# A change to a kernel

A Trainium2 kernel in raw Bass. Each change is traced through the code before it is run; then its result is given, and at the end why.

## The inputs

From the reference program:

~~~python
kernel_name = 'mk_xattn_seq_d2_seqx_r8_9a1179'
~~~

The reference program's inputs, by name, type and shape:

~~~text
x: float32 [4, 256, 256]
ctx_1024: float32 [4, 1601, 128]
mask_BxS2_bk0: bool [4, 1601]
L0_xattn_ln_q_g: float32 [256]
L0_xattn_ln_q_b: float32 [256]
L0_xattn_Wq: float32 [256, 1024]
L0_xattn_Wkv: float32 [128, 2048]
L0_xattn_Wo: float32 [1024, 256]
L0_xattn_attn_gate: float32 [1]
L0_xattn_ln_ff_g: float32 [256]
L0_xattn_ln_ff_b: float32 [256]
L0_xattn_W1: float32 [256, 1024]
L0_xattn_W2: float32 [1024, 256]
L0_xattn_ff_gate: float32 [1]
L1_xattn_W_mem: float32 [256, 128]
L1_xattn_W_gate: float32 [256, 512]
L1_xattn_b_gate: float32 [256]
L1_xattn_norm_w: float32 [256]
~~~

## The kernel

This version passes the check below. Parts that the changes do not touch are left out, as marked.

~~~python
import concourse.bass as bass
from concourse import mybir
from contextlib import ExitStack
F32 = mybir.dt.float32
F32R = mybir.dt.float32r
U8 = mybir.dt.uint8
ACT = mybir.ActivationFunctionType
ALU = mybir.AluOpType
AX = mybir.AxisListType
P = 128
BIG = 2.0 ** 100
RECIPROCAL_PARTS = 4
PAIRS = 8
KEY_GROUPS = 7
# ... lines 15 to 23 stand in the diff
def items(words):
    return [(w[0],) + tuple(int(n) for n in w.split(".")[1:]) for w in words.split()]
def row_phase(j):
    out = [("M", j + 1, 0), ("S", j, 0), ("M", j + 1, 1)]
    for g in range(1, KEY_GROUPS):
        out += [("M", j + 1, g + 1), ("S", j, g)]
    return out
def full_phase(j):
    units = range(4) if j % 2 == 0 else range(4, KEY_GROUPS)
    n = j // 2 + 1
    out = [("N", j + 1)] + items(FULL_EXTRAS.get(j, ""))
    for c in range(4):
        out += [("K", j + 2, c), ("L", j + 2, c), ("E", j - 1, c)]
        if c < len(units):
            out.append(("V", n, units[c]))
    return out + [("F", j - 1), ("R", j + 1)]
def column_phase(j):
    return [("U", j)] + items(COLUMN_EXTRAS.get(j, "")) + [("A", j), ("D", j)]
def body_order():
# ... lines 43 to 52 stand in the diff
def cross_attention_kernel(nc, x, media, media_mask, ln_q_g, ln_q_b, Wq, Wkv, Wo, attn_gate,
                           ln_ff_g, ln_ff_b, W1, W2, ff_gate, W_mem, W_gate, b_gate, norm_w, out):
    BATCH, TOK, DIM = x.shape
    KEYS, MED = media.shape[1:]
    INNER = Wq.shape[1]
    FF = W1.shape[1]
    HD = 64
    QT = TOK // P
    DT = DIM // P
    FT = FF // P
    KT = -(-KEYS // P)
    TAIL = KEYS - (KT - 1) * P
    GROUPS = -(-KT // 2)
    KPAD = KEYS + KEYS % 2
    assert QT == 2 and DT == 2 and MED == P and TOK == 256 and KT % 2 == 1
    CHUNKS = [(0, 402), (402, 802), (802, 1202), (1202, KPAD)]
    NCH = len(CHUNKS)
    REAL_CHUNKS = [(c0, min(c1, KEYS)) for c0, c1 in CHUNKS]
    LN_EPS, RMS_EPS = 1e-5, 1e-6
    Q_SCALE = HD ** -0.5
# ... lines 73 to 78 stand in the diff
    FIRST = first_order(BODY)
    LAST = [k for i in BODY if i[1] < AHEAD[i[0]] for k in [i] + items(LAST_EXTRAS.get(i, ""))]
    assert sorted(FIRST) == sorted(i for i in BODY if i[1] >= AHEAD[i[0]])
    USES_BANK = "TWGKVRAOM"
    def side_banks():
        table, n = {}, 0
        for item in BODY:
            if item[0] == "M":
                n += n % 2
            if item[0] in USES_BANK:
                table[item] = n % ABANKS
# ... lines 90 to 98 stand in the diff
        return (item[0], item[1] - AHEAD[item[0]]) + item[2:]
    def in_score_sets(order, item):
        return order is FIRST and item[0] == "M" and item[1] == PAIRS
    def occupants(order, held):
        table, held = {}, dict(held)
        for item in order:
            if item[0] in USES_BANK and not in_score_sets(order, item):
                table[item] = [held[k] for k in banks_of(order, item) if k in held]
                for k in banks_of(order, item):
                    held[k] = item
        return table, held
    IN_FIRST, held = occupants(FIRST, {})
    held = {k: back(i) for k, i in held.items()}
    IN_BODY, held_after = occupants(BODY, held)
    assert held == {k: back(i) for k, i in held_after.items()}
    IN_LAST, _ = occupants(LAST, held)
    x_v = x.rearrange("b (t p) d -> b p t d", p=P)
    out_v = out.rearrange("b (t p) d -> b p t d", p=P)
    media_full = media[:, 0:(KT - 1) * P, :].rearrange("b (t p) e -> b p t e", p=P)
    media_tail = media[:, (KT - 1) * P:KEYS, :]
    LANES = 2
    assert BATCH % LANES == 0
    with ExitStack() as ctx:
# ... lines 122 to 126 left out
        def sem(name):
            return ctx.enter_context(nc.semaphore(name))
# ... lines 129 to 138 left out
        nat0 = sb("nat0", [P, KT, MED])
        wk_hi, wk_lo = ph("wk_hi", [P, INNER], F32R), ph("wk_lo", [P, INNER], F32R)
        wv_hi, wv_lo = ph("wv_hi", [P, INNER], F32R), ph("wv_lo", [P, INNER], F32R)
        mt_hi, mt_lo = ph("mt_hi", [MED, KPAD], F32R), ph("mt_lo", [MED, KPAD], F32R)
        mt = ph("mt", [MED, KEYS])
        wq = ph("wq", [P, DT, INNER])
        mask8 = ph("mask8", [P, BATCH, KEYS], U8)
# ... lines 146 to 148 left out
        inv8 = ph("inv8", [P, KEYS], U8)
        msum = ph("msum", [P, 6])
        part = ph("part", [P, TUNITS])
        unread = ph("unread", [P, KEYS])
# ... lines 153 to 159 left out
        raw_kv = ring[:, 0:2, :, :, :].rearrange("p g h i q -> p (g h i q)")
# ... lines 161 to 188 left out
        pts = lanes("t_pt", [P, KT, TOK])
# ... lines 190 to 202 left out
        psum = ctx.enter_context(nc.psum_tensor("psum", [P, 4096], F32))
        score_set = [psum[:, 1024 * i:1024 * (i + 1)] for i in range(2)]
        aux = [psum[:, 512 * i:512 * (i + 1)] for i in range(4, 8)]
# ... lines 206 to 208 left out
        assert BANK["A", 6] == 0 and BANK["A", 7] == BANK["R", 7] == 3 and BANK["O", 0] == 2
        turn_psum = [score_set[1][:, 0:512], score_set[1][:, 512:1024], aux[0], aux[1]]
        gate_psum, wmt_psum = score_set[0], aux[3][:, 256:512]
        first_hidden = psum[:, 2560:3584]
        ff2_psum = [aux[2], aux[3], aux[2], aux[3]]
        x2t_bank = [aux[0], aux[0], lane_bank[0][0], lane_bank[1][0]]
        gm_bank = [aux[1], aux[1], lane_bank[0][0], lane_bank[1][0]]
        PIECES = [(0, 1024), (1024, 1536), (1536, KEYS)]
        PER = {"media_in": 32,
               "t_full": TUNITS, "w_full": 1, "g_full": PAIRS // 2, "k_full": NCH * PAIRS, "v_full": GROUPS * PAIRS // 2,
               "m_full": 2 * SCORE_STEPS * PAIRS, "r_full": PAIRS, "s_full": 2 * GROUPS * PAIRS, "ad_full": PAIRS,
               "o_full": 1,
               "k_hi": NCH * PAIRS, "v_in": GROUPS * PAIRS // 2, "q_hi": PAIRS // 2, "zt_in": 1, "nm_in": PAIRS,
               "p_ready": GROUPS * PAIRS, "od_in": PAIRS, "mt_hi": NCH, "part_in": TUNITS,
# ... lines 223 to 232 stand in the diff
        S = {n: sem("s_" + n) for n in NAMES}
        S.update({(n, lane): sem(f"s_{n}_{lane}") for n in LANE_NAMES for lane in range(LANES)})
        TAIL_STEPS = 3 * LANES
        ROUNDS = BATCH // LANES
        def need(eng, name, it, per, k):
            if it * per + k > 0:
                eng.wait_ge(S[name], it * per + k)
        def upto(eng, name, b, k):
            if b * PER[name] + k > 0:
                eng.wait_ge(S[name], b * PER[name] + k)
        def emptied(eng, b, item):
            kind, n = item[0], item[1]
            if kind == "K":
                upto(eng, "k_lo", b, n * NCH + item[2] + 1)
            elif kind == "V":
                upto(eng, "v_in", b, n * GROUPS + item[2] + 1)
            elif kind == "M":
                upto(eng, "m_max", b, n * SCORE_STEPS + item[2] + 1)
            elif kind == "T":
                upto(eng, "mt_in", b, n * TUNITS + item[2] + 1)
            elif kind == "R":
# ... lines 254 to 256 left out
            elif kind == "W":
                upto(eng, "zt_in", b, n + 1)
            elif kind == "G":
                upto(eng, "q_lo", b, n + 1)
            elif kind == "O":
                upto(eng, "x1_ready", b, n + 1)
        def split_mm(dst, parts):
            for n, (a, m) in enumerate(parts):
                mm = nc.tensor.matmul(dst, a, m, start=(n == 0), stop=(n == len(parts) - 1))
            return mm
        def hidden_psum(i, half):
            return first_hidden if (i, half) == (0, 0) else score_set[0] if half else score_set[1]
        def rows_of(t):
            return P if t < KT - 1 else TAIL
        def turned(u):
            return u * TURN * P, min((u + 1) * TURN * P, KEYS)
        block = ctx.enter_context(nc.Block())
# ... lines 274 to 284 stand in the diff
                sp.dma_start(mask8[:, i, :], media_mask[i:i + 1, :].broadcast_to([P, KEYS])).then_inc(S["x_in"], 16)
            for dst, src in (
                (gates[:, 0:1], attn_gate.rearrange("(a n) -> a n", a=1).broadcast_to([P, 1])),
                (gates[:, 1:2], ff_gate.rearrange("(a n) -> a n", a=1).broadcast_to([P, 1])),
            ):
                sp.dma_start(dst, src).then_inc(S["weights_in"], 16)
            for b in range(BATCH - 1):
                upto(sp, "t_full", b, TUNITS)
                sp.dma_start(nat0[:, 0:KT - 1, :], media_full[b + 1, :, :, :]).then_inc(S["media_in"], 16)
                sp.dma_start(nat0[0:TAIL, KT - 1, :], media_tail[b + 1, :, :]).then_inc(S["media_in"], 16)
            upto(sp, "t_full", BATCH - 1, TUNITS)
            upto(sp, "g_full", BATCH - 1, PAIRS // 2)
            upto(sp, "k_full", BATCH - 1, PAIRS * NCH)
            upto(sp, "v_full", BATCH - 1, PAIRS // 2 * GROUPS)
# ... lines 299 to 302 left out
            ):
                sp.dma_start(dst, src).then_inc(S["gate_weights_in"], 16)
# ... lines 305 to 308 left out
            ):
                sp.dma_start(dst, src).then_inc(S["late_weights_in"], 16)
            def store(it):
                for lane in range(LANES):
                    for t in range(QT):
                        need(sp, ("out_ready", lane), it, QT, t + 1)
                        sp.dma_start(out_v[it * LANES + lane, :, t, :], ress[lane][:, t, :])\
                            .then_inc(S["out_stored", lane], 16)
            for it in range(ROUNDS):
                for lane in range(LANES):
                    need(sp, ("u_psum", lane), it, 1, 0)
                    sp.dma_start(nats[lane][:, 0:KT - 1, :], media_full[it * LANES + lane, :, :, :])\
                        .then_inc(S["media_in", lane], 16)
                    sp.dma_start(nats[lane][0:TAIL, KT - 1, :], media_tail[it * LANES + lane, :, :])\
                        .then_inc(S["media_in", lane], 16)
# ... lines 324 to 326 left out
            for lane in range(LANES):
                sp.wait_ge(S["out_stored", lane], 16 * QT * ROUNDS)
        @block.gpsimd
        def _(pool):
            nc.gpsimd.memset(ident[:, :], 0.0).then_inc(S["identity"], 1)
            pool.wait_ge(S["identity"], 1)
            nc.gpsimd.affine_select(out=ident[:, :], in_=ident[:, :], compare_op=ALU.not_equal, fill=1.0,
                                    base=0, pattern=[[-1, P]], channel_multiplier=1).then_inc(S["identity"], 1)
            nc.gpsimd.memset(mhalf[:, :, :], -0.5).then_inc(S["identity"], 1)
            pool.wait_ge(S["identity"], 3)
            def reciprocal_root(lane, done):
                nc.gpsimd.tensor_tensor(rstd[:, lane, :], var[:, lane, :], mhalf[:, 0, :], ALU.pow).then_inc(S[done], 1)
            def sums(b, next_batch):
                for j in range(PAIRS):
# ... lines 341 to 348 left out
                        nc.gpsimd.tensor_tensor(acc[:, :, :, :], acc[:, :, :, :], ring[:, g, :, :, :], ALU.add)\
                            .then_inc(S["acc_done"], 1)
                    if next_batch and j == 3:
                        upto(pool, "var_ready", b, 2)
                        reciprocal_root(0, "rstd_ready")
                    if not next_batch and j == 4:
                        pool.wait_ge(S["ff_var"], BATCH - 1)
                        nc.gpsimd.tensor_tensor(rstd[:, 0:BATCH - 1, :], var[:, 0:BATCH - 1, :], mhalf[:, 0:BATCH - 1, :],
# ... lines 357 to 368 stand in the diff
            sums(BATCH - 1, False)
            pool.wait_ge(S["ff_var"], BATCH)
            reciprocal_root(BATCH - 1, "ff_rstd")
            for it in range(ROUNDS):
                for lane in range(LANES):
                    need(pool, ("ssq_ready", lane), it, 1, 1)
                    reciprocal_root(lane, ("rms_ready", lane))
        @block.scalar
        def _(act):
            def turned_in(i):
                act.wait_ge(S["ff_turned"], i + 1)
# ... lines 380 to 382 left out
                last.then_inc(S["ff_zt"], 1)
            def gelu(i, half):
                act.wait_ge(S["ff_hidden"], 2 * i + half + 1)
                if half == 0 and i >= LANES:
                    act.wait_ge(S["ff_out"], i - LANES + 1)
                nc.scalar.activation(gts[i % LANES][:, 4 * half:4 * half + 4, :],
                                     hidden_psum(i, half).rearrange("p (c q) -> p c q", c=4), ACT.Gelu)\
                    .then_inc(S["ff_gelu"], 1)
            def x2_turned(i):
                act.wait_ge(S["x2t_psum"], i + 1)
                nc.scalar.copy(zts[i][:, :, :], x2t_bank[i].rearrange("p (t q) -> p t q", t=DT))\
                    .then_inc(S["x2t_ready"], 1)
            def memory_hi(i):
                act.wait_ge(S["gm_psum"], i + 1)
                nc.scalar.activation(gms_hi[i % LANES][:, :], gm_bank[i][:, 0:TOK], ACT.Copy, scale=L1_SCALE)\
                    .then_inc(S["gm_hi_ready"], 1)
# ... lines 399 to 403 left out
            def softmax(it, lane, t):
                need(act, ("l1_max", lane), it, QT, t + 1)
                nc.scalar.activation(p1s[lane][:, t, 0:KEYS], lane_psum[lane][:, 0:KEYS], ACT.Exp,
                                     bias=l1max[lane][:, t:t + 1],
                                     accum_out=l1den[lane][:, t:t + 1]).then_inc(S["l1_exp", lane], 1)
            def probabilities_in(it, lane):
                for u in range(0, GROUPS, 2):
                    need(act, ("pt_psum", lane), it, GROUPS, u + 1)
                    r = rows_of(2 * u)
                    w = 2 if 2 * u + 1 < KT else 1
                    nc.scalar.copy(pts[lane][0:r, 2 * u:2 * u + w, :],
                                   lane_bank[lane][u % 4][0:r, 0:w * TOK].rearrange("p (t q) -> p t q", t=w))\
                        .then_inc(S["pt_act", lane], 1)
            def u_in(it, lane):
                need(act, ("u_psum", lane), it, 1, 1)
                nc.scalar.copy(uts[lane][:, :], lane_bank[lane][3][:, 0:TOK]).then_inc(S["u_ready", lane], 1)
            def context_in(it, lane):
                need(act, ("ct_psum", lane), it, 1, 1)
                nc.scalar.copy(cts[lane][:, :, :], lane_bank[lane][2].rearrange("p (t q) -> p t q", t=DT))\
                    .then_inc(S["ct_ready", lane], 1)
            def finish(it, lane):
                for t in range(QT):
                    need(act, ("fused_ready", lane), it, QT, t + 1)
                    nc.scalar.activation(squares[lane][:, t, :], fuseds[lane][:, t, :], ACT.Square,
                                         accum_out=l1sum[lane][:, t:t + 1]).then_inc(S["square_ready", lane], 1)
            def media_hi(it, lane, piece):
                c0, c1 = PIECES[piece]
                need(act, ("media_t_psum", lane), it, len(PIECES), piece + 1)
                nc.scalar.copy(mts_hi[lane][:, c0:c1], lane_psum[lane][:, c0:c1]).then_inc(S["media_hi", lane], 1)
            act.dma_start(xs[:, 0, :, :], x_v[0, :, :, :]).then_inc(S["x0_in"], 16)
            for i, row in enumerate((ln_q_g, ln_q_b, ln_ff_g, ln_ff_b)):
                act.dma_start(normrows[i * DT:(i + 1) * DT, :], row.rearrange("(t p) -> t p", p=P))\
                    .then_inc(S["norms_in"], 16)
            def attention(b, order):
                if order is FIRST:
                    act.wait_ge(S["norms_psum"], 1)
                    nc.scalar.copy(norms[:, :, :], score_set[0][:, 0:4 * DT].rearrange("p (a t) -> p a t", a=4))\
                        .then_inc(S["norms_ready"], 1)
# ... lines 442 to 453 stand in the diff
                    elif kind == "T":
                        c0, c1 = turned(item[2])
                        upto(act, "mt_in", b, n * TUNITS + item[2] + 1)
                        nc.scalar.activation(unread[:, c0:c1], mt[:, c0:c1], ACT.Copy,
                                             accum_out=part[:, item[2]:item[2] + 1]).then_inc(S["part_in"], 1)
                    elif kind == "I":
                        upto(act, "inv_ready", b, n + 1)
                        upto(act, "s_full", b, n * PER["s_full"])
                        r = (slice(32, 64), slice(96, 128))[item[2]]
                        nc.scalar.activation(maskrow[r, 0:KEYS], inv8[r, :], ACT.Copy, scale=-BIG)\
                            .then_inc(S["maskrow_ready"], 1)
                    elif kind == "W":
                        upto(act, "w_full", b, n + 1)
                        for t in range(DT):
                            last = nc.scalar.activation(zt[:, t, :], bank[:, t * TOK:(t + 1) * TOK], ACT.Identity,
                                                        scale=norms[:, 0, t:t + 1], bias=norms[:, 1, t:t + 1])
                        last.then_inc(S["zt_in"], 1)
                    elif kind == "G":
                        upto(act, "g_full", b, n + 1)
                        upto(act, "qs_ready", b, n // (PAIRS // 2) + 1)
                        m = 2 * n % PAIRS
                        nc.scalar.activation(q_hi[:, m:m + 2, :], bank.rearrange("p (a q) -> p a q", a=2),
                                             ACT.Copy, scale=qs[:, 0:1]).then_inc(S["q_hi"], 1)
                    elif kind == "K":
                        c0, c1 = CHUNKS[item[2]]
                        upto(act, "k_full", b, n * NCH + item[2] + 1)
                        nc.scalar.copy(k_hi[:, n % 2, c0:c1], bank[:, 0:c1 - c0]).then_inc(S["k_hi"], 1)
                    elif kind == "V":
# ... lines 482 to 484 left out
                        w = 2 if 2 * u + 1 < KT else 1
                        nc.scalar.copy(v[0:r, n % 2, 2 * u:2 * u + w, :],
                                       bank[0:r, 0:w * 256].rearrange("p (t n) -> p t n", t=w))\
                            .then_inc(S["v_in"], 1)
                    elif kind == "R":
                        upto(act, "r_full", b, n + 1)
                        if order is LAST and n == PAIRS - 1:
                            nc.scalar.copy(wmt[:, :], wmt_psum).then_inc(S["wmt_ready"], 1)
                        nc.scalar.copy(nm[:, :], bank[:, 0:TOK]).then_inc(S["nm_in"], 1)
                    elif kind == "D":
                        upto(act, "ad_full", b, n + 1)
                        upto(act, "ot_ready", b, n)
                        nc.scalar.copy(od[:, :], aux[BANK[("A", n)]]).then_inc(S["od_in"], 1)
                    elif kind == "S":
# ... lines 499 to 504 stand in the diff
                                                 ACT.Exp).then_inc(S["p_ready"], 1)
                        else:
                            nc.scalar.activation(ring[0:TAIL, g, :, 0, :],
                                                 score_set[m % 2].rearrange("p (h i q) -> p h i q", h=2, i=2)
                                                 [0:TAIL, :, 0, :], ACT.Exp).then_inc(S["p_ready"], 1)
                    elif kind == "z":
                        turned_in(n)
                    elif kind == "w":
                        act.wait_ge(S["wg_psum"], 1)
                        nc.scalar.copy(wg[:, :, :], gate_psum.rearrange("p (f n) -> p f n", f=2 * DT))\
                            .then_inc(S["wg_ready"], 1)
                    elif kind == "g":
                        gelu(n, item[2])
            attention(-1, FIRST)
            act.wait_ge(S["weights_in"], 16 * 3)
            nc.scalar.activation(gates[:, :], gates[:, :], ACT.Tanh).then_inc(S["gates_ready"], 1)
# ... lines 521 to 563 left out
        def _(dve):
# ... lines 565 to 570 left out
            nc.vector.memset(mt_lo[:, KEYS:KPAD].bitcast(F32), 0.0).then_inc(S["consts"], 1)
            dve.wait_ge(S["identity"], 3)
            nc.vector.tensor_copy(identr[:, :], ident[:, :]).then_inc(S["consts"], 1)
            dve.wait_ge(S["x0_in"], 16)
            def tail_step(instruction):
                steps[1] += 1
                instruction.then_inc(S["tail_step"], 1)
                dve.wait_ge(S["tail_step"], steps[1])
            def statistics(i):
# ... lines 580 to 586 left out
                nc.vector.tensor_scalar(var[:, i, :], mv[:, i, :, 1], LN_EPS, None, ALU.add).then_inc(S["ff_var"], 1)
            def normalised(i):
                dve.wait_ge(S["ff_rstd"], 2 if i == BATCH - 1 else 1)
# ... lines 590 to 592 left out
                last.then_inc(S["ff_z"], 1)
            def ff_sum(i):
                dve.wait_ge(S["ff_out"], i + 1)
# ... lines 596 to 598 left out
                last.then_inc(S["x2_ready"], 1)
            def memory_lo(i):
                dve.wait_ge(S["gm_hi_ready"], i + 1)
                nc.vector.scalar_tensor_tensor(gms_lo[i % LANES][:, :], gm_bank[i][:, 0:TOK], L1_SCALE,
                                               gms_hi[i % LANES][:, :].bitcast(F32), ALU.mult, ALU.subtract)\
                    .then_inc(S["gm_lo_ready"], 1)
            def media_lo(it, lane, piece):
                c0, c1 = PIECES[piece]
# ... lines 607 to 610 left out
            def maximum(it, lane, t):
# ... lines 612 to 615 left out
                nc.vector.tensor_scalar(l1max[lane][:, t:t + 1], l1top[lane][:, 0:1], l1top[lane][:, 1:2], -1.0,
                                        ALU.max, ALU.mult).then_inc(S["l1_max", lane], 1)
# ... lines 618 to 631 left out
            def fuse(it, lane):
                for t in range(QT):
                    need(dve, ("gate_ready", lane), it, QT, t + 1)
                    tail_step(nc.vector.scalar_tensor_tensor(fuseds[lane][:, t, :], gate_s[lane][:, t, :], 1.0,
                                                             cxs[lane][:, t, :], ALU.add, ALU.mult))
                    nc.vector.scalar_tensor_tensor(fuseds[lane][:, t, :], fuseds[lane][:, t, :], 0.5,
                                                   xs[:, it * LANES + lane, t, :], ALU.mult, ALU.add)\
                        .then_inc(S["fused_ready", lane], 1)
            def mean_square(it, lane):
                need(dve, ("square_ready", lane), it, QT, QT)
                nc.vector.tensor_scalar(var[:, lane, :], l1sum[lane][:, :], 1.0 / DIM, RMS_EPS, ALU.mult, ALU.add)\
                    .then_inc(S["ssq_ready", lane], 1)
            def result(it, lane):
                need(dve, ("rms_ready", lane), it, 1, 1)
                need(dve, ("out_stored", lane), it, 16 * QT, 0)
                for t in range(QT):
                    nc.vector.scalar_tensor_tensor(ress[lane][:, t, :], fuseds[lane][:, t, :],
                                                   rstd[:, lane, t:t + 1], normw[:, :],
                                                   ALU.mult, ALU.mult).then_inc(S["out_ready", lane], 1)
            def attention(b, order):
                steps[0] = 0
                def step(instruction):
                    steps[0] += 1
                    instruction.then_inc(S["attention_step"], 1)
                    upto(dve, "attention_step", b, PER["attention_step"] + steps[0])
                for item in order:
                    kind, n = item[0], item[1]
                    if kind in USES_BANK:
                        bank = aux[bank_of(order, item)]
                    if kind == "X":
                        for t in range(QT):
                            last = nc.vector.bn_stats(stat[:, 0, t, :], xs[:, b + 1, t, :])
                        step(last)
                        nc.vector.memset(var[:, 0, :], 0.0)
                        for t in range(QT):
                            last = nc.vector.bn_aggr(mv[:, 0, t, :], stat[:, 0, t, :])
                        step(last)
                        nc.vector.tensor_scalar(var[:, 0, :], mv[:, 0, :, 1], LN_EPS, None, ALU.add)\
                            .then_inc(S["var_ready"], 1)
                    elif kind == "Z":
                        upto(dve, "rstd_ready", b, 2)
                        for t in range(QT):
                            last = nc.vector.tensor_scalar(z[:, t, :], xs[:, b + 1, t, :], mv[:, 0, t, 0:1],
# ... lines 675 to 699 stand in the diff
                        nc.vector.scalar_tensor_tensor(mt[:, c0:c1], inv8[:, c0:c1], msum[:, 5:6], mt[:, c0:c1],
                                                       ALU.mult, ALU.add).then_inc(S["mt_mixed"], 1)
                    elif kind == "P":
                        c0, c1 = REAL_CHUNKS[item[2]]
# ... lines 704 to 711 stand in the diff
                                                       ALU.mult, ALU.subtract).then_inc(S["q_lo"], 1)
                    elif kind == "L":
                        c0, c1 = CHUNKS[item[2]]
                        upto(dve, "k_hi", b, n * NCH + item[2] + 1)
                        nc.vector.tensor_tensor(k_lo[:, n % 2, c0:c1], aux[bank_of(order, ("K",) + item[1:])][:, 0:c1 - c0],
                                                k_hi[:, n % 2, c0:c1].bitcast(F32), ALU.subtract)\
                            .then_inc(S["k_lo"], 1)
                    elif kind == "M":
                        c, t = divmod(item[2], QT)
                        c0, c1 = CHUNKS[c]
                        upto(dve, "m_full", b, 2 * (n * SCORE_STEPS + item[2] + 1))
                        if in_score_sets(order, item):
                            pair = score_set[item[2] % 2].rearrange("p (h n) -> p h n", h=2)
                        else:
                            pair = aux_pair[BANK[item] // 2]
                        nc.vector.tensor_reduce(mx[:, t, :, c], pair[:, :, 0:min(c1, KEYS) - c0],
                                                axis=AX.X, op=ALU.max).then_inc(S["m_max"], 1)
                    elif kind == "N":
                        upto(dve, "m_max", b, (n + 1) * SCORE_STEPS)
                        nc.vector.tensor_reduce(m4[:, :, :], mx[:, :, :, :], axis=AX.X, op=ALU.max)\
                            .then_inc(S["m4_ready"], 1)
                        upto(dve, "m4_ready", b, n + 1)
                        if order is FIRST:
                            dve.wait_ge(S["consts"], 2)
                        nc.vector.tensor_scalar(negl[:, :, :, 0:HD // 2],
                                                m4[:, :, :].unsqueeze(3).broadcast_to([P, QT, 2, HD // 2]),
                                                -1.0, None, ALU.mult).then_inc(S["negl_ready"], 1)
# ... lines 739 to 772 left out
            dve.wait_ge(S["x_in"], 32 * (BATCH - 1))
            dve.wait_ge(S["gates_ready"], 1)
# ... lines 775 to 788 left out
            for it in range(ROUNDS):
# ... lines 790 to 805 left out
                if it:
                    dve.wait_ge(S["late_weights_in"], 16 * 3)
# ... lines 808 to 822 left out
        def _(pe):
            mm = nc.tensor.matmul
            HEAD_ROWS = (slice(0, HD), slice(HD, P))
            pe.wait_ge(S["identity"], 3)
# ... lines 827 to 832 left out
            def turn_z(i):
                pe.wait_ge(S["ff_z"], i + 1)
# ... lines 835 to 838 left out
                else:
                    pe.wait_ge(S["ff_gelu"], 1)
                transpose_tokens(turn_psum[i], zs[i]).then_inc(S["ff_turned"], 1)
            def turn_gate_weights():
# ... lines 843 to 847 left out
                last.then_inc(S["wg_psum"], 1)
            def hidden(i, half):
                pe.wait_ge(S["ff_zt"], i + 1)
                if (i, half) == (0, 0):
                    pe.wait_ge(S["late_weights_in"], 16 * 3)
# ... lines 853 to 856 left out
                else:
                    pe.wait_ge(S["ff_gelu"], 2 * (i - 1) + half + 1)
# ... lines 859 to 863 left out
                last.then_inc(S["ff_hidden"], 1)
            def ff_out(i):
                if i == 0:
                    pe.wait_ge(S["x1_ready"], BATCH)
                elif i >= 2:
                    pe.wait_ge(S["x2_ready"], i - 1)
                for t in range(QT):
                    for f in range(FT):
                        if t == 0 and f % 4 == 0:
                            pe.wait_ge(S["ff_gelu"], 2 * i + f // 4 + 1)
                        last = mm(ff2_psum[i][:, t * DIM:(t + 1) * DIM], gts[i % LANES][:, f, t * P:(t + 1) * P],
                                  w2[:, f, :], start=(f == 0), stop=(f == FT - 1))
                last.then_inc(S["ff_out"], 1)
            def turn_x2(i):
                pe.wait_ge(S["x2_ready"], i + 1)
                if i == 0:
                    pe.wait_ge(S["ff_zt"], 3)
                elif i == 1:
                    pe.wait_ge(S["x2t_ready"], 1)
                transpose_tokens(x2t_bank[i], xs[:, i, :, :]).then_inc(S["x2t_psum"], 1)
            def turned_memory(i):
                pe.wait_ge(S["x2t_ready"], i + 1)
                if i == 0:
                    pe.wait_ge(S["ff_zt"], BATCH)
                elif i == 1:
                    pe.wait_ge(S["gm_lo_ready"], 1)
                for t in range(DT):
                    last = mm(gm_bank[i][:, 0:TOK], wm[:, t, :], zts[i][:, t, :], start=(t == 0), stop=(t == DT - 1))
                last.then_inc(S["gm_psum"], 1)
# ... lines 893 to 900 left out
            def scores(it, lane, t):
                if t == 0:
                    pe.wait_ge(S["gm_lo_ready"], it * LANES + lane + 1)
# ... lines 904 to 907 left out
                hi, lo = mts_hi[lane], mts_lo[lane]
                for n, c0 in enumerate(range(0, KPAD, 512)):
                    c1 = min(c0 + 512, KPAD)
# ... lines 911 to 931 left out
            def weighted_media(it, lane):
                for t in range(KT):
                    r = rows_of(t)
                    last = mm(lane_bank[lane][3][:, 0:TOK], nats[lane][0:r, t, :], pts[lane][0:r, t, :],
                              start=(t == 0), stop=(t == KT - 1))
# ... lines 937 to 956 left out
            def attention(b, order):
                if order is FIRST:
                    pe.wait_ge(S["norms_in"], 16 * 4)
                    nc.tensor.transpose(score_set[0][:, 0:4 * DT], normrows[:, :], ident[0:4 * DT, 0:4 * DT])\
                        .then_inc(S["norms_psum"], 1)
                held = IN_FIRST if order is FIRST else IN_BODY if order is BODY else IN_LAST
                for item in order:
                    kind, n = item[0], item[1]
                    if kind in USES_BANK:
                        bank = aux[bank_of(order, item)]
# ... lines 967 to 973 stand in the diff
                            last = nc.tensor.transpose(bank[:, i * P:i * P + r], nat0[0:r, t, :], ident[0:r, 0:r])
                        last.then_inc(S["t_full"], 1)
                    elif kind == "W":
# ... lines 977 to 984 stand in the diff
                            for t in range(DT):
                                last = mm(bank[:, i * TOK:(i + 1) * TOK], wq[:, t, c0:c0 + P], zt[:, t, :],
                                          start=(t == 0), stop=(t == DT - 1))
                        last.then_inc(S["g_full"], 1)
                    elif kind == "K":
# ... lines 990 to 995 stand in the diff
                        w = slice(n % PAIRS * P, (n % PAIRS + 1) * P)
                        split_mm(bank[:, 0:c1 - c0], [(wk_hi[:, w], mt_hi[:, c0:c1]), (wk_hi[:, w], mt_lo[:, c0:c1]),
                                                      (wk_lo[:, w], mt_hi[:, c0:c1])]).then_inc(S["k_full"], 1)
                    elif kind == "V":
                        u = item[2]
                        if n == PAIRS // 2:
                            upto(pe, "mt_lo", b, NCH + min(u + 1, NCH))
                            if order is FIRST:
                                pe.wait_ge(S["kv_split"], 2)
                        m = n % (PAIRS // 2)
                        w = slice(m * 256, (m + 1) * 256)
                        for i, t in enumerate(range(2 * u, min(2 * u + 2, KT))):
                            r = rows_of(t)
                            k = slice(t * P, t * P + r)
                            last = split_mm(bank[0:r, i * 256:(i + 1) * 256],
                                            [(mt_hi[:, k], wv_hi[:, w]), (mt_hi[:, k], wv_lo[:, w]),
                                             (mt_lo[:, k], wv_hi[:, w])])
                        last.then_inc(S["v_full"], 1)
                    elif kind == "M":
                        c, t = divmod(item[2], QT)
                        c0, c1 = CHUNKS[c]
                        if t == 0:
                            upto(pe, "k_hi", b, n * NCH + c + 1)
                        if item[2] == 0:
                            upto(pe, "q_hi", b, n // 2 + 1)
                        if in_score_sets(order, item):
# ... lines 1022 to 1024 left out
                        else:
                            pair = aux_pair[BANK[item] // 2]
                        for h, rows in enumerate(HEAD_ROWS):
                            mm(pair[:, h, 0:c1 - c0], q_hi[rows, n % PAIRS, t * P:(t + 1) * P],
                               k_hi[rows, n % 2, c0:c1], start=True, stop=True).then_inc(S["m_full"], 1)
                    elif kind == "R":
                        upto(pe, "negl_ready", b, n + 1)
                        for t in range(QT):
                            last = mm(bank[:, t * P:(t + 1) * P], negl[:, t, :, :].rearrange("p h d -> p (h d)"),
                                      identr[:, :], start=True, stop=True)
                        if order is LAST and n == PAIRS - 1:
                            pe.wait_ge(S["gate_weights_in"], 16 * 3)
# ... lines 1037 to 1039 left out
                    elif kind == "S":
# ... lines 1041 to 1048 left out
                        if order is LAST and n == PAIRS - 1 and g < 2:
                            pe.wait_ge(*((S["wg_ready"], 1) if g else (S["ff_zt"], 2)))
# ... lines 1051 to 1078 left out
                    elif kind == "D":
                        upto(pe, "acc_ready", b, n + 1)
                        bank = aux[BANK[("A", n)]]
# ... lines 1082 to 1085 left out
                    elif kind == "O":
                        if order is LAST:
                            pe.wait_ge(S["ff_gelu"], 1)
# ... lines 1089 to 1101 left out
            pe.wait_ge(S["weights_in"], 16 * 3)
# ... lines 1103 to 1117 left out
            pe.wait_ge(S["ff_gelu"], 2 * BATCH)
            turn_media(0, 0, 0, KT)
            pe.wait_ge(S["x2t_ready"], 2)
            pe.wait_ge(S["gm_lo_ready"], 2)
            turn_media(0, 1, 0, 8)
            ff_out(3)
            pe.wait_ge(S["x2_ready"], 3)
            turn_media(0, 1, 8, KT - 1)
            for it in range(ROUNDS):
                scores(it, 0, 0)
                if it == 0:
                    pe.wait_ge(S["x2_ready"], BATCH)
# ... lines 1130 to 1148 left out
                if it < ROUNDS - 1:
                    pe.wait_ge(S["gm_lo_ready"], LANES * (it + 1) + 1)
                    turn_media(it + 1, 0, 0, 8)
                gate(it, 1)
                if it < ROUNDS - 1:
                    need(pe, ("gate_ready", 0), it, QT, QT)
                    turn_media(it + 1, 0, 8, KT)
                    pe.wait_ge(S["gm_lo_ready"], LANES * (it + 1) + 2)
# ... lines 1157 to 1178 left out
~~~

## The check

Each version is built for the chip and then run in the instruction-level simulator with its race detector on. The run must end, and the outputs must be finite and agree with the reference within bounds. A version can fail by a data race, a semaphore race, a deadlock, NaN or inf, wrong values, a read of memory that it has not written, or a refusal by the build. The simulator fills memory that was never written with NaN and refuses most reads of bytes that still belong to an earlier tile.

## Change 1, to the kernel above

~~~diff
--- before.py
+++ after.py
@@ -15,9 +15,9 @@
 SCORE_STEPS = 8
 AHEAD = {"S": PAIRS, "M": PAIRS, "N": PAIRS, "R": PAIRS, "K": PAIRS, "L": PAIRS, "U": PAIRS, "A": PAIRS, "D": PAIRS, "E": PAIRS,
          "F": PAIRS, "V": PAIRS // 2, "G": PAIRS // 2, "O": 1, "H": 1, "T": 1, "B": 1, "C": 1, "Y": 1, "P": 1, "X": 1, "Z": 1,
-         "W": 1, "I": 1}
-FULL_EXTRAS = {2: "G.3", 3: "T.1.0 T.1.1 T.1.2", 4: "T.1.3 T.1.4", 5: "W.1", 6: "G.4", 7: "G.5", 9: "O.0 H.0 G.6"}
-COLUMN_EXTRAS = {2: "B.1", 3: "X.1", 4: "Z.1 C.1 Y.1.0 Y.1.1 Y.1.2 Y.1.3", 5: "P.1.0 P.1.1 P.1.2 P.1.3", 7: "I.1.0 I.1.1"}
+         "W": 1, "I": 1, "J": 1, "Q": PAIRS // 2}
+FULL_EXTRAS = {2: "G.3 Q.3", 3: "T.1.0 T.1.1 T.1.2", 4: "T.1.3 T.1.4", 5: "W.1", 6: "G.4 Q.4", 7: "G.5 Q.5", 9: "O.0 H.0 G.6 Q.6"}
+COLUMN_EXTRAS = {2: "B.1 J.1", 3: "X.1", 4: "Z.1 C.1 Y.1.0 Y.1.1 Y.1.2 Y.1.3", 5: "P.1.0 P.1.1 P.1.2 P.1.3", 7: "I.1.0 I.1.1"}
 LAST_EXTRAS = {("A", 2): "s.0", ("A", 3): "s.1", ("A", 4): "s.2", ("A", 5): "n.0 n.1 n.2", ("F", 5): "z.0 z.1",
                ("R", 7): "w.0 h.0.0", ("S", 7, 6): "h.0.1 g.0.0 g.0.1", ("A", 7): "h.1.0",
                ("D", 7): "z.2 g.1.0 h.1.1 g.1.1"}
@@ -43,10 +43,10 @@
     return [i for j in range(2, PAIRS + 2) for i in row_phase(j) + full_phase(j) + column_phase(j)]
 def first_order(body):
     ahead = [i for i in body if i[1] >= AHEAD[i[0]]]
-    early = items("""X.1 B.1 I.1.0 T.1.0 T.1.1 Z.1 T.1.2 W.1 T.1.3 T.1.4 C.1 Y.1.0 P.1.0 Y.1.1 P.1.1 Y.1.2 P.1.2 Y.1.3 P.1.3 G.4
-                     K.8.0 K.8.1 K.8.2 K.8.3 M.8.0 M.8.1 L.8.0 M.8.2 M.8.3 L.8.1 L.8.2 L.8.3 I.1.1 V.4.0 M.8.4 V.4.1 M.8.5 V.4.2
-                     M.8.6 V.4.3 M.8.7 V.4.4 N.8 V.4.5 V.4.6 K.9.0 L.9.0 K.9.1 L.9.1 R.8 K.9.2 L.9.2 K.9.3 L.9.3""")
-    behind_scores = items("G.5")
+    early = items("""X.1 B.1 Z.1 T.1.0 T.1.1 T.1.2 T.1.3 W.1 T.1.4 G.4 J.1 C.1 Y.1.0 Y.1.1 P.1.0 K.8.0 Y.1.2 P.1.1 K.8.1 Y.1.3 P.1.2
+                     K.8.2 P.1.3 L.8.0 M.8.0 M.8.1 K.8.3 L.8.1 Q.4 M.8.2 M.8.3 I.1.0 V.4.0 V.4.1 L.8.2 M.8.4 M.8.5 V.4.2 V.4.3
+                     L.8.3 M.8.6 M.8.7 I.1.1 V.4.4 K.9.0 K.9.1 N.8 R.8 L.9.0 L.9.1 K.9.2 L.9.2 K.9.3 L.9.3 V.4.5 S.8.0""")
+    behind_scores = items("V.4.6 G.5 Q.5")
     others = [i for i in ahead if i not in early + behind_scores]
     cut = others.index(("N", PAIRS + 1))
     return early + others[:cut] + behind_scores + others[cut:]
@@ -73,6 +73,7 @@
     L1_SCALE = float(DIM) ** -0.5
     TURN = 3
     TUNITS = -(-KT // TURN)
+    NEAR = 4 * HD
     assert (INNER // (2 * HD), GROUPS, NCH * QT, TUNITS) == (PAIRS, KEY_GROUPS, SCORE_STEPS, 5)
     ABANKS = 4
     BODY = body_order()
@@ -90,9 +91,10 @@
                 n += 2 if item[0] == "M" else 1
         return table
     BANK = side_banks()
-    FIRST_KEYS = (3, 1, 0, 2)
+    FIRST_BANKS = dict(zip(items("T.1.0 T.1.1 T.1.2 T.1.3 W.1 T.1.4 G.4 K.8.0 K.8.1 K.8.2 K.8.3 V.4.5"),
+                           (0, 1, 2, 3, 1, 0, 2, 3, 0, 1, 3, 0)))
     def bank_of(order, item):
-        return FIRST_KEYS[item[2]] if order is FIRST and item[:2] == ("K", PAIRS) else BANK[item]
+        return FIRST_BANKS.get(item, BANK[item]) if order is FIRST else BANK[item]
     def banks_of(order, item):
         return [bank_of(order, item) + i for i in range(2 if item[0] == "M" else 1)]
     def back(item):
@@ -223,10 +225,10 @@
                "k_lo": NCH * PAIRS, "m_max": SCORE_STEPS * PAIRS, "m4_ready": PAIRS, "negl_ready": PAIRS,
                "q_lo": PAIRS // 2, "mt_in": TUNITS, "rec_ready": RECIPROCAL_PARTS * PAIRS, "ot_ready": PAIRS,
                "x1_ready": 1, "mt_mixed": NCH, "mt_lo": NCH, "inv_ready": 1, "qs_ready": 1, "var_ready": 1, "z_ready": 1,
-               "maskrow_ready": 2, "attention_step": 7,
+               "maskrow_ready": 2, "attention_step": 6, "mask_summed": 1,
                "acc_done": (GROUPS - 2) * PAIRS, "acc_folded": PAIRS, "acc_ready": PAIRS, "rstd_ready": 1}
         NAMES = list(PER) + """norms_in norms_psum norms_ready wk_in wv_in wq_in weights_in consts identity kv_hi kv_split
-            gates_ready gate_weights_in wg_psum wg_ready wmt_ready late_weights_in ff_var ff_rstd ff_z ff_turned ff_zt ff_hidden ff_gelu ff_out x2_ready x2t_psum x2t_ready gm_psum gm_hi_ready gm_lo_ready x0_in x_in mask0_in tail_step""".split()
+            gates_ready gate_weights_in wg_psum wg_ready wmt_ready late_weights_in ff_var ff_rstd ff_z ff_turned ff_zt ff_hidden ff_gelu ff_out x2_ready x2t_psum x2t_ready gm_psum gm_hi_ready gm_lo_ready x0_in x_in mask0_in media0_in tail_step""".split()
         LANE_NAMES = """media_in media_t_psum media_hi media_lo pad_ready
             l1_scores l1_max l1_exp pt_psum pt_act pt_dve u_psum u_ready ctx_psum ctx_ready ct_psum ct_ready gate_psum
             gate_ready fused_ready square_ready ssq_ready rms_ready out_ready out_stored""".split()
@@ -274,11 +276,14 @@
         @block.sync
         def _(sp):
             sp.dma_start(mask8[:, 0, :], media_mask[0:1, :].broadcast_to([P, KEYS])).then_inc(S["mask0_in"], 16)
-            sp.dma_start(nat0[:, 0:KT - 1, :], media_full[0, :, :, :]).then_inc(S["media_in"], 16)
+            sp.dma_start(nat0[:, 0:2 * TURN, :], media_full[0, :, 0:2 * TURN, :]).then_inc(S["media0_in"], 16)
+            sp.dma_start(nat0[:, 2 * TURN:KT - 1, :], media_full[0, :, 2 * TURN:KT - 1, :]).then_inc(S["media_in"], 16)
             sp.dma_start(nat0[0:TAIL, KT - 1, :], media_tail[0, :, :]).then_inc(S["media_in"], 16)
-            sp.dma_start(raw_kv[:, 0:INNER], Wkv[:, 0:INNER]).then_inc(S["wk_in"], 16)
-            sp.dma_start(wq[:, :, :], Wq.rearrange("(t p) n -> p t n", p=P)).then_inc(S["wq_in"], 16)
-            sp.dma_start(raw_kv[:, INNER:2 * INNER], Wkv[:, INNER:2 * INNER]).then_inc(S["wv_in"], 16)
+            wq_v = Wq.rearrange("(t p) n -> p t n", p=P)
+            for w in (slice(0, NEAR), slice(NEAR, INNER)):
+                sp.dma_start(raw_kv[:, w], Wkv[:, w]).then_inc(S["wk_in"], 16)
+                sp.dma_start(wq[:, :, w], wq_v[:, :, w]).then_inc(S["wq_in"], 16)
+                sp.dma_start(raw_kv[:, INNER:2 * INNER][:, w], Wkv[:, INNER:2 * INNER][:, w]).then_inc(S["wv_in"], 16)
             sp.dma_start(wo[:, :, :], Wo.rearrange("(t p) n -> p t n", p=P)).then_inc(S["weights_in"], 16)
             for i in range(1, BATCH):
                 sp.dma_start(xs[:, i, :, :], x_v[i, :, :, :]).then_inc(S["x_in"], 16)
@@ -357,12 +362,16 @@
                                                 ALU.pow).then_inc(S["ff_rstd"], 1)
             upto(pool, "var_ready", 0, 1)
             reciprocal_root(0, "rstd_ready")
-            pool.wait_ge(S["wk_in"], 16)
-            nc.gpsimd.tensor_copy(wk_hi[:, :], raw_kv[:, 0:INNER]).then_inc(S["kv_hi"], 1)
-            for i, (lo, hi) in enumerate(((wk_lo, wk_hi), (wv_lo, wv_hi))):
-                pool.wait_ge(S["kv_hi"], i + 1)
-                nc.gpsimd.tensor_tensor(lo[:, :], raw_kv[:, i * INNER:(i + 1) * INNER], hi[:, :].bitcast(F32),
-                                        ALU.subtract).then_inc(S["kv_split"], 1)
+            for n, w in enumerate((slice(0, NEAR), slice(NEAR, INNER))):
+                if n:
+                    pool.wait_ge(S["mt_lo"], NCH)
+                for i, (name, lo, hi) in enumerate((("wk_in", wk_lo, wk_hi), ("wv_in", wv_lo, wv_hi))):
+                    raw = raw_kv[:, i * INNER:(i + 1) * INNER]
+                    pool.wait_ge(S[name], 16 * (n + 1))
+                    nc.gpsimd.tensor_copy(hi[:, w], raw[:, w]).then_inc(S["kv_hi"], 1)
+                    pool.wait_ge(S["kv_hi"], 2 * n + i + 1)
+                    nc.gpsimd.tensor_tensor(lo[:, w], raw[:, w], hi[:, w].bitcast(F32), ALU.subtract)\
+                        .then_inc(S["kv_split"], 1)
             sums(0, True)
             for b in range(1, BATCH - 1):
                 sums(b, True)
@@ -442,12 +451,15 @@
                     act.wait_ge(S["norms_ready"], 1)
                 for item in order:
                     kind, n = item[0], item[1]
-                    if order is FIRST and item == ("I", 1, 1):
-                        act.wait_ge(S["wv_in"], 16)
-                        nc.scalar.copy(wv_hi[:, :], raw_kv[:, INNER:2 * INNER]).then_inc(S["kv_hi"], 1)
                     if kind in USES_BANK:
                         bank = aux[bank_of(order, item)]
-                    if kind == "P":
+                    if kind == "B":
+                        if order is FIRST:
+                            act.wait_ge(S["mask0_in"], 16)
+                        upto(act, "qs_ready", b, n)
+                        nc.scalar.activation(unread[:, :], mask8[:, b + 1, :], ACT.Copy, accum_out=msum[:, 0:1])\
+                            .then_inc(S["mask_summed"], 1)
+                    elif kind == "P":
                         c0, c1 = REAL_CHUNKS[item[2]]
                         upto(act, "mt_mixed", b, NCH * n + item[2] + 1)
                         nc.scalar.copy(mt_hi[:, c0:c1], mt[:, c0:c1]).then_inc(S["mt_hi"], 1)
@@ -499,6 +511,8 @@
                         g = item[2]
                         m = n * GROUPS + g
                         upto(act, "s_full", b, 2 * (m + 1))
+                        if order is FIRST and item == ("S", PAIRS, 0):
+                            act.wait_ge(S["kv_split"], 4)
                         if g < GROUPS - 1:
                             nc.scalar.activation(ring[:, g, :, :, :],
                                                  score_set[m % 2].rearrange("p (h i q) -> p h i q", h=2, i=2),
@@ -675,25 +689,24 @@
                                                            rstd[:, 0, t:t + 1], ALU.subtract, ALU.mult)
                         last.then_inc(S["z_ready"], 1)
                     elif kind == "B":
-                        if order is FIRST:
-                            dve.wait_ge(S["mask0_in"], 16)
-                        step(nc.vector.reduce_sum(msum[:, 0:1], mask8[:, b + 1, :], axis=AX.X))
+                        upto(dve, "mask_summed", b, n + 1)
                         nc.vector.tensor_scalar(msum[:, 1:2], msum[:, 0:1], 0.5, None, ALU.is_le)
                         step(nc.vector.tensor_scalar(msum[:, 2:3], msum[:, 0:1], 1.0, None, ALU.max))
                         nc.vector.tensor_scalar(qs[:, :], msum[:, 1:2], -Q_SCALE, Q_SCALE, ALU.mult, ALU.add)\
                             .then_inc(S["qs_ready"], 1)
                         step(nc.vector.reciprocal(msum[:, 3:4], msum[:, 2:3]))
+                    elif kind == "J":
                         nc.vector.tensor_scalar(inv8[:, :], mask8[:, b + 1, :], msum[:, 1:2], 0.5, ALU.max, ALU.is_lt)\
                             .then_inc(S["inv_ready"], 1)
                     elif kind == "T":
                         c0, c1 = turned(item[2])
                         upto(dve, "t_full", b, n * TUNITS + item[2] + 1)
-                        upto(dve, "inv_ready", b, n + 1)
-                        nc.vector.scalar_tensor_tensor(mt[:, c0:c1], inv8[:, c0:c1], 0.5, bank[:, 0:c1 - c0],
-                                                       ALU.is_lt, ALU.mult).then_inc(S["mt_in"], 1)
+                        nc.vector.scalar_tensor_tensor(mt[:, c0:c1], mask8[:, b + 1, c0:c1], msum[:, 1:2],
+                                                       bank[:, 0:c1 - c0], ALU.max, ALU.mult).then_inc(S["mt_in"], 1)
                     elif kind == "C":
                         upto(dve, "part_in", b, (n + 1) * TUNITS)
                         step(nc.vector.reduce_sum(msum[:, 4:5], part[:, :], axis=AX.X))
+                        upto(dve, "inv_ready", b, n + 1)
                         step(nc.vector.tensor_scalar(msum[:, 5:6], msum[:, 4:5], msum[:, 3:4], None, ALU.mult))
                     elif kind == "Y":
                         c0, c1 = REAL_CHUNKS[item[2]]
@@ -704,8 +717,9 @@
                         upto(dve, "mt_hi", b, NCH * n + item[2] + 1)
                         nc.vector.tensor_tensor(mt_lo[:, c0:c1], mt[:, c0:c1], mt_hi[:, c0:c1].bitcast(F32),
                                                 ALU.subtract).then_inc(S["mt_lo"], 1)
-                    elif kind == "G":
+                    elif kind == "Q":
                         upto(dve, "q_hi", b, n + 1)
+                        bank = aux[bank_of(order, ("G", n))]
                         m = 2 * n % PAIRS
                         nc.vector.scalar_tensor_tensor(q_lo[:, m:m + 2, :], bank.rearrange("p (a q) -> p a q", a=2),
                                                        qs[:, 0:1], q_hi[:, m:m + 2, :].bitcast(F32),
@@ -967,7 +981,9 @@
                         for previous in dict.fromkeys(held.get(item, [])):
                             emptied(pe, b, previous)
                     if kind == "T":
-                        if item[2] == 0:
+                        if order is FIRST and item[2] == 0:
+                            pe.wait_ge(S["media0_in"], 16)
+                        elif item[2] == 2 * (order is FIRST):
                             upto(pe, "media_in", b, 32 * (n + 1))
                         for i, t in enumerate(range(TURN * item[2], min(TURN * (item[2] + 1), KT))):
                             r = rows_of(t)
@@ -977,8 +993,8 @@
                         upto(pe, "z_ready", b, n + 1)
                         transpose_tokens(bank, z).then_inc(S["w_full"], 1)
                     elif kind == "G":
-                        if order is FIRST and n == PAIRS // 2:
-                            pe.wait_ge(S["wq_in"], 16)
+                        if order is FIRST and n < PAIRS // 2 + 2:
+                            pe.wait_ge(S["wq_in"], 16 * (n - PAIRS // 2 + 1))
                         upto(pe, "zt_in", b, n // (PAIRS // 2) + 1)
                         for i in range(2):
                             c0 = (2 * n + i) % PAIRS * P
@@ -990,6 +1006,8 @@
                         if order is FIRST and item == ("K", PAIRS, 0):
                             pe.wait_ge(S["consts"], 1)
                             pe.wait_ge(S["kv_split"], 1)
+                        if order is FIRST and item == ("K", PAIRS + 2, 0):
+                            pe.wait_ge(S["kv_split"], 4)
                         if n == PAIRS:
                             upto(pe, "mt_lo", b, NCH + item[2] + 1)
                         c0, c1 = CHUNKS[item[2]]
~~~

### Trace

1. Hunks in order.
 - Item tables: J (inv8) leaves B, and Q (q_lo) leaves G.
 - `first_order`: new FIRST order, with S.8.0 placed early.
 - `NEAR = 256`.
 - `FIRST_BANKS` replaces `FIRST_KEYS`.
 - PER: `attention_step` 7 to 6, new `mask_summed`; NAMES gains `media0_in`.
 - SP queue: nat0 load split; Wkv and Wq loads split at column 256, two DMAs each on `wk_in`, `wq_in`, `wv_in`.
 - Pool: hi/lo weight split in two rounds.
 - ACT: wv_hi copy removed, mask sum added into `unread` and msum[:,0:1], `kv_split` wait before S.8.0.
 - DVE: B, J, T, C and Q changed.
 - PE: T, G and K waits changed.

2. Item accounting. J has AHEAD 1 and Q has AHEAD 4. FIRST therefore receives J.1, Q.4, Q.5 and Q.6; LAST receives Q.3. `early` lists J.1 and Q.4, `behind_scores` lists Q.5, and Q.6 stays in others. Neither letter is in `USES_BANK`, so BANK is unchanged. The sorted assertion holds.

3. `attention_step`: X has two steps. B had three (reduce, max, reciprocal) and now has two. C has two. The total is 6, matching PER.

4. Do the FIRST banks deadlock? On PE, T.1.0 to T.1.3 take banks 0, 1, 2, 3. W.1 on bank 1 waits for `mt_in` of T.1.1. T.1.4 on bank 0 waits for T.1.0. G.4 on 2 follows T.1.2, K.8.0 on 3 follows T.1.3, K.8.1 on 0 follows T.1.4, and K.8.2 on 1 follows W's `zt_in`. K.8.3 on 3 waits for `k_lo` 1. DVE reaches L.8.0 after P.1.3, and P.1.3 needs only ACT's P.1.3, which stands behind K.8.1 and K.8.2 on ACT. K.8.2 needs `mt_lo` 3, given by P.1.2 earlier on DVE. No cycle appears. `held` is built from `bank_of`, so the printed `emptied` calls follow the new banks; G is freed at `q_lo`, which Q now increments.

5. nat0. T.1.0 and T.1.1 read tiles 0 to 5 behind `media0_in` 16, and one DMA alone increments that name. T.1.2 reads tiles 6 to 8 and waits for `media_in` at -32 + 64 = 32, the full sum of two DMAs. In BODY the wait returns to item 0. This is sound.

6. Mask sum on ACT. FIRST waits for `mask0_in`. For batch 0, `qs_ready` needs 0; in BODY b=0 it needs 1, after DVE has finished both reads of msum[:,0:1]. Is mask8[:,1,:] landed for ACT in BODY? B.1 stands in column_phase(2), after R.3. R.3 needs `r_full`, PE's R needs `negl_ready` of N.3, and DVE produces that in the body. The line `dve.wait_ge(S["x_in"], 32 * (BATCH - 1))` is printed after the omitted block holding FIRST's call; its exact place relative to the body call is not fully visible, but that chain would carry it.

7. `unread` is written by B and then by T on ACT. T waits for `mt_in`, DVE's T follows its `mask_summed` wait, so the two writes are ordered.

8. T on DVE: max(mask, all-masked) times bank equals the old (inv < 0.5) times bank for 0/1 masks. msum[:,1:2] is covered by the following step's wait. It has one PSUM tensor, one SBUF tensor and a pointer scalar, which is legal. C waits for `inv_ready` before Y reads inv8, and I on ACT waits for it as well.

9. Ring over raw_kv. ACT's S.8.0 writes ring slot 0 only after `kv_split` 4. The pool's second round needs `mt_lo` 4, which comes from P.1.3, earlier than S.8.0. No cycle, and later S items follow on ACT.

10. Weight columns. K.8 and K.9 read columns 0 to 255, V.4 reads 0 to 255 behind `kv_split` 2, and K.8 waits for `kv_split` 1. K.10.0 waits for 4 and precedes V.5.0 in full_phase(8). G.4 reads wq 0 to 255 and G.5 reads 256 to 511 behind 32. Coverage by column is right, provided each DMA wait means what it intends.

11. Now those waits. SP issues, with no wait in the loop:
 `sp.dma_start(raw_kv[:, w], Wkv[:, w]).then_inc(S["wk_in"], 16)` for w = 0:256, then again for 256:1024, and likewise for wq and wv. The pool waits `pool.wait_ge(S[name], 16 * (n + 1))`, so 16 in round 0. PE waits `pe.wait_ge(S["wq_in"], 16)` for G.4.
 Could another increment meet the 16? Both DMAs of a name may be in flight. The Trainium skill's DMA page states that each participating engine posts its own +1 and that two DMAs in flight on one semaphore let a wait for the first pass early through the second's completions. It also states that completion is not FIFO per issuing engine.
 With 16 engines each, for example 15 increments from the first DMA and one from the second reach 16 while one engine's share, eight partitions, of columns 0:256 is missing. `tensor_copy(hi[:, w], raw[:, w])` then reads unlanded bytes.

12. Is the pair separated by something else? Between the two `wk_in` DMAs SP issues only the near wq and wv loads, also without waits. Nothing on SP waits for `wk_in` 16 before the second DMA is issued. The pool's earlier wait on `var_ready` and `rstd_ready` concerns xs only and does not order the weight DMAs. PE's G.4 wait is open in the same way; `zt_in` carries no weight DMA. The suspicion stands.

13. Comparison with the other multi-DMA semaphores printed: `norms_in` waits 16*4, `weights_in` 16*3, `gate_weights_in` 16*3, `late_weights_in` 16*3, `x_in` 32*(BATCH-1), `media_in` 32, and `out_stored` all of QT. Each is a wait for the whole issued sum. The first-needed loads have their own names: `x0_in`, `mask0_in`, `media0_in`. The partial waits at 16 on `wk_in`, `wv_in` and `wq_in` are the exception.

14. Weighing. Bank order, order of items, step counts, mask arithmetic and the ring overlay close. The remaining fault is structural and present on every schedule: a wait of 16 on a semaphore with two unordered DMAs of 16 outstanding. The consequent data race on raw_kv and wq comes from the same cause; the ambiguous wait is met first. The forecast is a semaphore race at the near-half weight waits, with `wk_in` or `wq_in` the likely first report.

Verdict before the run: it fails with a semaphore race (chance of passing: 14 in 100).

### Result

The version failed with a semaphore race.

~~~text
SemaphoreRace: Pool (I-130) waits for semaphore $145 s_wk_in >= 16, which can be met by SP (I-56) (incremented it to 16) and also by SP (I-59) (incremented it to 32): on hardware the wait may pass after either.
~~~

## Trying a fix

Step 11 found this fault: I-130 is the Pool's round 0 wait for `s_wk_in` >= 16, I-56 the near-column load and I-59 the far-column load. Each half needs its own semaphore. `wv_in` and `wq_in` carry the same slip and are mended too.

~~~diff
--- before.py
+++ after.py
@@ -228,5 +228,5 @@
                "maskrow_ready": 2, "attention_step": 6, "mask_summed": 1,
                "acc_done": (GROUPS - 2) * PAIRS, "acc_folded": PAIRS, "acc_ready": PAIRS, "rstd_ready": 1}
-        NAMES = list(PER) + """norms_in norms_psum norms_ready wk_in wv_in wq_in weights_in consts identity kv_hi kv_split
+        NAMES = list(PER) + """norms_in norms_psum norms_ready wk0_in wv0_in wq0_in wk_in wv_in wq_in weights_in consts identity kv_hi kv_split
             gates_ready gate_weights_in wg_psum wg_ready wmt_ready late_weights_in ff_var ff_rstd ff_z ff_turned ff_zt ff_hidden ff_gelu ff_out x2_ready x2t_psum x2t_ready gm_psum gm_hi_ready gm_lo_ready x0_in x_in mask0_in media0_in tail_step""".split()
         LANE_NAMES = """media_in media_t_psum media_hi media_lo pad_ready
@@ -281,8 +281,8 @@
             sp.dma_start(nat0[0:TAIL, KT - 1, :], media_tail[0, :, :]).then_inc(S["media_in"], 16)
             wq_v = Wq.rearrange("(t p) n -> p t n", p=P)
-            for w in (slice(0, NEAR), slice(NEAR, INNER)):
-                sp.dma_start(raw_kv[:, w], Wkv[:, w]).then_inc(S["wk_in"], 16)
-                sp.dma_start(wq[:, :, w], wq_v[:, :, w]).then_inc(S["wq_in"], 16)
-                sp.dma_start(raw_kv[:, INNER:2 * INNER][:, w], Wkv[:, INNER:2 * INNER][:, w]).then_inc(S["wv_in"], 16)
+            for half, w in (("0_in", slice(0, NEAR)), ("_in", slice(NEAR, INNER))):
+                sp.dma_start(raw_kv[:, w], Wkv[:, w]).then_inc(S["wk" + half], 16)
+                sp.dma_start(wq[:, :, w], wq_v[:, :, w]).then_inc(S["wq" + half], 16)
+                sp.dma_start(raw_kv[:, INNER:2 * INNER][:, w], Wkv[:, INNER:2 * INNER][:, w]).then_inc(S["wv" + half], 16)
             sp.dma_start(wo[:, :, :], Wo.rearrange("(t p) n -> p t n", p=P)).then_inc(S["weights_in"], 16)
             for i in range(1, BATCH):
@@ -366,7 +366,7 @@
                 if n:
                     pool.wait_ge(S["mt_lo"], NCH)
-                for i, (name, lo, hi) in enumerate((("wk_in", wk_lo, wk_hi), ("wv_in", wv_lo, wv_hi))):
+                for i, (name, lo, hi) in enumerate((("wk", wk_lo, wk_hi), ("wv", wv_lo, wv_hi))):
                     raw = raw_kv[:, i * INNER:(i + 1) * INNER]
-                    pool.wait_ge(S[name], 16 * (n + 1))
+                    pool.wait_ge(S[name + ("_in" if n else "0_in")], 16)
                     nc.gpsimd.tensor_copy(hi[:, w], raw[:, w]).then_inc(S["kv_hi"], 1)
                     pool.wait_ge(S["kv_hi"], 2 * n + i + 1)
@@ -995,5 +995,5 @@
                     elif kind == "G":
                         if order is FIRST and n < PAIRS // 2 + 2:
-                            pe.wait_ge(S["wq_in"], 16 * (n - PAIRS // 2 + 1))
+                            pe.wait_ge(S["wq0_in" if n == PAIRS // 2 else "wq_in"], 16)
                         upto(pe, "zt_in", b, n // (PAIRS // 2) + 1)
                         for i in range(2):
~~~

Each of the six weight loads now has a semaphore that no other DMA increments, so every wait for 16 means that its own half has landed. The printed tables then give 131 semaphores; with `s_wk_in` at $145 before the patch, the numbers likely end near 230, below 256. A wait on the old totals in a left-out line would deadlock, and the first report may have hidden a fault in the new item order. Both look less likely than a pass. Chance of passing: 82 in 100.

The patched version passed the check.

The pass confirms that no wait in the patched version draws the report, and the check found no second fault behind it; it was not run on a chip. The patch cures the fault and gives up only three more semaphores; the loads still overlap. "Each half needs its own semaphore" is too strict: holding back each far load until the wait on its near load had passed, or until SP itself had waited for the near load's full 16, would also serve. The `wv` and `wq` hunks were not tested alone.

## Why change 1 failed

The message says that the wait may pass after either DMA. The Trainium skill's DMA page gives the rule behind it: each participating engine posts its own +1, completion is not FIFO per issuing engine, and two DMAs in flight on one semaphore let a wait pass early, with stale partitions seen on trn2. In the starting kernel each of these names carried one DMA, so 16 was the whole sum. By that page the fault could give stale weights on a chip; this kernel was not run on one.

The trace in hindsight. The forecast was right. Step 11 decided it, and step 12 confirmed that nothing on SP separates the two DMAs. One detail in step 12 is false: the pool waits on `var_ready` only, and `rstd_ready` is what `reciprocal_root(0, "rstd_ready")` increments. The step's conclusion does not depend on it. Recounted: `attention_step` is 2 + 2 + 2 = 6, `media_in` is -32 + 64 = 32, K.8.2 needs `mt_lo` 3, and G.5 reads columns 256 to 511 behind 32. Step 6 rested partly on left-out lines for the order of `x_in` before the body's mask sum. Step 14 named `wk_in` or `wq_in` as the likely first report; the message settles it as `wk_in`. The patched version keeps the item order, banks and mask sum, and the check raised nothing against them.

To carry over. When one DMA is split into several on the same semaphore, check every wait for less than the issued total: unless the later DMA is held back until that wait has passed, or until the increments that the wait counts have all arrived, give each part its own semaphore or wait for the whole total.
